# A change to a kernel

A Trainium2 kernel in Tile for eight cores. Each change is traced through the code before it is run; then its result is given, and at the end why.

## The inputs

From the reference program:

~~~python
kernel_name = 'mk_recurrent_d1_jaxref_r8_5989d0'
_drawn_inputs = setup_float32
def setup_float32(seed: int=0):
    np.random.seed(seed)
    _w = jnp.asarray
    def _L0_attn_setup():
        import jax, jax.numpy as jnp
        import numpy as np
        import math
        B, S, DM = (1, 256, 512)
        H, HKV, HD = (32, 8, 128)
        EPS = 1e-06
        NEG_INF = -1e+30
        def _alibi_slopes(n_heads: int) -> np.ndarray:
            start = 2 ** (-2 ** (-(math.log2(n_heads) - 3)))
            return np.array([start * start ** i for i in range(n_heads)], dtype=np.float32)
        def _rmsnorm(t, w):
            tf = t.astype(jnp.float32)
            inv = jax.lax.rsqrt(jnp.mean(tf * tf, axis=-1, keepdims=True) + EPS)
            return (tf * inv * w).astype(t.dtype)
        key = jax.random.key(0)
        ks = jax.random.split(key, 5)
        std = 0.02
        return {'x': jax.random.normal(ks[0], (B, S, DM), dtype=jnp.float32), 'Wq': jax.random.normal(ks[1], (H * HD, DM), dtype=jnp.float32) * std, 'Wk': jax.random.normal(ks[2], (HKV * HD, DM), dtype=jnp.float32) * std, 'Wv': jax.random.normal(ks[3], (HKV * HD, DM), dtype=jnp.float32) * std, 'Wo': jax.random.normal(ks[4], (H * HD, DM), dtype=jnp.float32).T * (std / math.sqrt(2 * 32)), 'q_norm_w': jnp.ones((HD,), dtype=jnp.float32), 'k_norm_w': jnp.ones((HD,), dtype=jnp.float32)}
    _L0_attn_in = _L0_attn_setup()
    def _L0_ffn_setup():
        import jax, jax.numpy as jnp
        import numpy as np
        ALPHA = 32
        R = 16
        SCALING = ALPHA / R
        key = jax.random.key(0)
        k1, k2, k3, k4 = jax.random.split(key, 4)
        B_, S, D = (4, 256, 512)
        H, r, O = (8, R, 512)
        x = jax.random.normal(k1, (B_, S, D), dtype=jnp.float32)
        A = jax.random.normal(k2, (H, r, D), dtype=jnp.float32) * 0.02
        Bm = jax.random.normal(k3, (H, O, r), dtype=jnp.float32) * 0.02
        Wr = jax.random.normal(k4, (H, D), dtype=jnp.float32) * 0.02
        br = jnp.zeros((H,), dtype=jnp.float32)
        return {'x': x, 'A': A, 'B': Bm, 'Wr': Wr, 'br': br}
    _L0_ffn_in = _L0_ffn_setup()
    _d = {'L0_attn_x': _L0_attn_in['x'], 'L0_attn_Wq': _L0_attn_in['Wq'], 'L0_attn_Wk': _L0_attn_in['Wk'], 'L0_attn_Wv': _L0_attn_in['Wv'], 'L0_attn_Wo': _L0_attn_in['Wo'], 'L0_attn_q_norm_w': _L0_attn_in['q_norm_w'], 'L0_attn_k_norm_w': _L0_attn_in['k_norm_w'], 'L0_ffn_A': _L0_ffn_in['A'], 'L0_ffn_B': _L0_ffn_in['B'], 'L0_ffn_Wr': _L0_ffn_in['Wr'], 'L0_ffn_br': _L0_ffn_in['br']}
    _x0 = _d['L0_attn_x']
    _d['L0_attn_x'] = jax.random.normal(jax.random.fold_in(jax.random.key(0), 1), (2, 512, 512), dtype=_x0.dtype)
    del _x0
    return _d
def setup_float32(seed=0):
    import zlib
    import numpy as np
    out = dict(_drawn_inputs(seed))
    spreads = {'L0_attn_q_norm_w': (1.0, 0.6), 'L0_attn_k_norm_w': (1.0, 0.6), 'L0_ffn_br': (0.0, 0.8)}
    factors = {'L0_attn_Wq': 8.0,
     'L0_attn_Wk': 8.0,
     'L0_attn_Wv': 8.0,
     'L0_attn_Wo': 8.0,
     'L0_ffn_A': 8.0,
     'L0_ffn_B': 8.0,
     'L0_ffn_Wr': 8.0}
    for name, (base, spread) in spreads.items():
        noise = np.random.default_rng([zlib.crc32(name.encode()), seed]).standard_normal(out[name].shape)
        drawn = base * np.exp(spread * noise) if base else spread * noise
        out[name] = jnp.asarray(drawn.astype(out[name].dtype))
    for name, factor in factors.items():
        out[name] = (out[name] * factor).astype(out[name].dtype)
    return out
def setup_inputs():
    return {k: jnp.asarray(v).astype(jnp.bfloat16) for k, v in setup_float32(0).items()}
~~~

## The kernel

This version passes the check below.

~~~python
import ml_dtypes
import numpy as np
from concourse import mybir
import concourse.bass as bass
from concourse.libnrt import get_dma_mask_from_physical, logical_to_physical_core_id, PhysicalAddress
BF = mybir.dt.bfloat16
F32 = mybir.dt.float32
AF = mybir.ActivationFunctionType
OP = mybir.AluOpType
AX = mybir.AxisListType
ET = mybir.EngineType
SHIFT = 13.0
GUARD = 68.0 ** 2 / 128.0
ROWMAX = float(np.exp(2.5))
P = 128
def input_shard_spec():
    j = ("core_b", "hbm")
    return {
        "L0_attn_x": ("core_a", None, None),
        "L0_attn_Wq": (j, None),
        "L0_attn_Wk": (j, None),
        "L0_attn_Wv": (j, None),
        "L0_attn_Wo": (None, j),
        "L0_ffn_B": (None, j, None),
    }
def _ranks(arm):
    lg = arm.logical
    base = lg - lg % 8
    return lg % 8, [logical_to_physical_core_id(base + r, arm.node_id_4, trn_type="TRN2") for r in range(8)]
def _engines(src, dst, lo, n):
    m = get_dma_mask_from_physical(src, dst)
    e = [k for k in range(16) if m >> k & 1]
    return sum(1 << k for k in e[lo:lo + n])
class _Plan:
    LAG = 0.13
    def __init__(self, banks):
        self.banks = banks
        self.tasks = {}
    def add(self, name, eng, deps=(), fn=None, take=None, give=(), ready=0.0, extra=0.0):
        opts = eng if isinstance(eng, list) else [eng]
        self.tasks[name] = dict(name=name, opts=opts, deps=tuple(deps), fn=fn, take=take, give=give, ready=ready, extra=extra)
    def solve(self):
        T = self.tasks
        users = {n: [] for n in T}
        for n, t in T.items():
            for d in t["deps"]:
                users[d].append(n)
        rank = {}
        def depth(n):
            if n not in rank:
                t = T[n]
                rank[n] = min(c for _, c in t["opts"]) + t["extra"] + self.LAG + max([depth(u) for u in users[n]], default=0.0)
            return rank[n]
        for n in T:
            depth(n)
        givers = {}
        for n, t in T.items():
            for a in t["give"]:
                givers.setdefault(a, set()).add(n)
        slots = {b: [0.0] * k for b, k in self.banks.items()}
        free, end, used, left, order = {}, {}, {}, set(T), []
        while left:
            cand = []
            for n in left:
                t = T[n]
                if any(d not in end for d in t["deps"]):
                    continue
                base = max([end[d] + self.LAG for d in t["deps"]] + [t["ready"]])
                if t["take"]:
                    if not slots[t["take"]]:
                        continue
                    base = max(base, min(slots[t["take"]]) + self.LAG)
                e, c = min(t["opts"], key=lambda o: max(base, free.get(o[0], 0.0)) + o[1])
                cand.append((max(base, free.get(e, 0.0)), -rank[n], n, e, c))
            assert cand, "no task can start: " + " ".join(sorted(left))
            first = min(c[0] for c in cand)
            best = min(cand)
            same = [c for c in cand if c[3] == best[3] and c[0] <= first + 0.03]
            start, _, n, e, c = min(same, key=lambda c: c[1])
            t = T[n]
            if t["take"]:
                sl = slots[t["take"]]
                sl.remove(min(sl))
                used[n] = t["take"]
            free[e] = start + c
            end[n] = start + c + t["extra"]
            for a in t["give"]:
                givers[a].discard(n)
                if not givers[a]:
                    slots[used[a]].append(max(end[m] for m in T if a in T[m]["give"] and m in end))
            order.append((start, len(order), n, e))
            left.discard(n)
        order.sort()
        self.length = max(end.values())
        return [(n, e) for _, _, n, e in order]
    def issue(self):
        for n, e in self.solve():
            if self.tasks[n]["fn"]:
                self.tasks[n]["fn"](e)
def kernel(tc, ins, outs):
    nc = tc.nc
    out = outs[0]
    x, wq, wk, wv, wo = (ins["L0_attn_" + n] for n in ("x", "Wq", "Wk", "Wv", "Wo"))
    fa, fb, wr, br = (ins["L0_ffn_" + n] for n in ("A", "B", "Wr", "br"))
    qw, kw = ins["L0_attn_q_norm_w"], ins["L0_attn_k_norm_w"]
    pos = np.arange(P)
    rel = pos[None, :] - pos[:, None]
    tab_np = np.zeros((4, P, 2, 4, 4, P), np.float32)
    for c in range(4):
        for i in range(8):
            for d in range(4):
                dd = rel + P * d
                tab_np[c, :, i // 4, d, i % 4, :] = np.where(dd >= 0, np.exp(SHIFT - 2.0 ** (-0.25 * (8 * c + i + 1)) * dd), 0.0)
    tab_t = nc.inline_tensor(tab_np.astype(ml_dtypes.bfloat16), name="decay")
    slope_np = np.zeros((4, P, 8), np.float32)
    for c in range(4):
        for i in range(8):
            slope_np[c, :, i] = 2.0 ** (-0.25 * (8 * c + i + 1)) * P ** 0.5
    slope_t = nc.inline_tensor(slope_np, name="slopes")
    with (
        tc.sbuf_pool(name="cst", bufs=1) as cst,
        tc.sbuf_pool(name="wrk", bufs=4) as wrk,
        tc.sbuf_pool(name="wk8", bufs=8) as wk8,
        tc.sbuf_pool(name="wk2", bufs=2) as wk2,
        tc.sbuf_pool(name="wk20", bufs=12) as wk20,
        tc.psum_pool(name="psR", bufs=2) as psR,
        tc.psum_pool(name="psS", bufs=2) as psS,
        tc.psum_pool(name="psT", bufs=2) as psT,
        tc.psum_pool(name="psV", bufs=2) as psV,
    ):
        xt = cst.tile([P, 4, 512], BF, name="xt")
        xv = x[0].rearrange("(t p) d -> p t d", p=P)
        nc.sync.dma_start(out=xt[:, 0:1, :], in_=xv[:, 0:1, :])
        nc.scalar.dma_start(out=xt[:, 1:2, :], in_=xv[:, 1:2, :])
        nc.sync.dma_start(out=xt[:, 2:3, :], in_=xv[:, 2:3, :])
        nc.scalar.dma_start(out=xt[:, 3:4, :], in_=xv[:, 3:4, :])
        nc.scalar.preload_act_table_set("natural_log_exp_and_others")
        wkn = cst.tile([P, 2, 512], BF, name="wkn")
        nc.sync.dma_start(out=wkn[:], in_=wk[:, :].rearrange("(g p) d -> p g d", p=P))
        wqn = [cst.tile([P, 2, 512], BF, name=f"wqn{i}") for i in range(4)]
        wqv = wq[:, :].rearrange("(i g p) d -> i p g d", i=4, p=P)
        wvn = cst.tile([P, 2, 512], BF, name="wvn")
        qk_w = cst.tile([P, 2], BF, name="qk_w")
        nc.sync.dma_start(out=wqn[0][:], in_=wqv[0])
        nc.sync.dma_start(out=qk_w[:, 0:1], in_=qw[:].rearrange("(p o) -> p o", o=1))
        nc.sync.dma_start(out=qk_w[:, 1:2], in_=kw[:].rearrange("(p o) -> p o", o=1))
        nc.sync.dma_start(out=wqn[1][:], in_=wqv[1])
        nc.sync.dma_start(out=wvn[:], in_=wv[:, :].rearrange("(g p) d -> p g d", p=P))
        pid = nc.sync.partition_id()
        nc.sync.dma_start(out=wqn[2][:], in_=wqv[2])
        dtab = [cst.tile([P, 4, 4, P], BF, name=f"dtab{g}") for g in range(2)]
        tabv = tab_t[bass.ds(pid % 4, 1)].rearrange("o p g d h q -> g (o p) d h q")
        nc.sync.dma_start(out=wqn[3][:], in_=wqv[3])
        nc.sync.dma_start(out=dtab[0][:], in_=tabv[0])
        fan = cst.tile([P, 512], BF, name="fan")
        nc.sync.dma_start(out=fan[:], in_=fa[:, :, :].rearrange("h r d -> (h r) d"))
        wrn = cst.tile([8, 512], BF, name="wrn")
        nc.sync.dma_start(out=wrn[:], in_=wr[:, :])
        brt = cst.tile([P, 8], BF, name="brt")
        nc.sync.dma_start(out=brt[:], in_=br[:].partition_broadcast(P))
        fbn = cst.tile([P, 8, 16], BF, name="fbn")
        nc.sync.dma_start(out=fbn[:], in_=fb[:, :, :].rearrange("h o r -> o h r"))
        won = [cst.tile([P, 2, 1024], BF, name=f"won{i}") for i in range(2)]
        wov = wo[:, :].rearrange("(i g p) d -> i p g d", i=2, p=P)
        for i in range(2):
            nc.sync.dma_start(out=won[i][:], in_=wov[i])
        nc.sync.dma_start(out=dtab[1][:], in_=tabv[1])
        xs = cst.tile([P, 4, P], BF, name="xs")
        nc.sync.dma_start(out=xs[:], in_=xv[:, :, bass.ds((pid % 4) * P, P)])
        slope = cst.tile([P, 8], F32, name="slope")
        nc.sync.dma_start(out=slope[:], in_=slope_t[bass.ds(pid % 4, 1)].rearrange("o p i -> (o p) i"))
        ones = cst.tile([P, P], BF, name="ones")
        nc.vector.memset(ones[:], 1.0)
        warm = cst.tile([P, 512], BF, name="warm")
        nc.vector.memset(warm[:], 0.0)
        epsq = cst.tile([P, 3], F32, name="epsq")
        nc.vector.memset(epsq[:, 0:1], 1e-6)
        nc.vector.memset(epsq[:, 1:2], 1e-5)
        nc.vector.memset(epsq[:, 2:3], P * 1e-6)
        hot = cst.tile([P, 16], BF, name="hot")
        nc.vector.memset(hot[:], 0.0)
        nc.vector.memset(hot[:, 0:16:5], 1.0)
        ident = cst.tile([P, P], BF, name="ident")
        nc.gpsimd.affine_select(out=ident[:], in_=ones[:], pattern=[[1, P]], compare_op=OP.is_equal, fill=0.0, base=0, channel_multiplier=-1)
        vt = cst.tile([P, 4, 2, 129], BF, name="vt")
        nc.gpsimd.memset(vt[:, :, :, 128:129], 1.0)
        wqk = cst.tile([P, 1], F32, name="wqk")
        nc.gpsimd.tensor_tensor(wqk[:], qk_w[:, 0:1], qk_w[:, 1:2], OP.mult)
        wab = cst.tile([P, 1], F32, name="wab")
        gd = cst.tile([P, 2], BF, name="gd")
        nc.gpsimd.memset(gd[:, 0:1], 1.0)
        big = cst.tile([P, 4, 2, 512], BF, name="big")
        recv = cst.tile([P, 4, 4, P], BF, name="recv")
        def warm_up(n):
            for i in range(n):
                ps = psV.tile([P, 512], F32, name="psv")
                nc.tensor.matmul(ps[:], lhsT=ones[:], rhs=warm[:], start=True, stop=True)
        plan = _Plan({"R": 2, "S": 2, "V": 2, "T": 2})
        add = plan.add
        pool = {"R": (psR, "psr"), "S": (psS, "pss"), "V": (psV, "psv"), "T": (psT, "pst")}
        eng = {"dve": nc.vector, "pool": nc.gpsimd}
        bank = {}
        def take(name, tag, shape, dt):
            p, nm = pool[tag]
            bank[name] = p.tile(shape, dt, name=nm)
            return bank[name]
        def copy(e, dst, src):
            if e == "act":
                nc.scalar.copy(dst, src)
            else:
                eng[e].tensor_copy(dst, src)
        EV512 = [("dve", 0.35), ("act", 0.5)]
        EV1024 = [("dve", 0.61), ("act", 0.92)]
        EVF = [("dve", 0.61), ("act", 0.49)]
        st = cst.tile([P, 4, 6], F32, name="st")
        mv = cst.tile([P, 4, 2], F32, name="mv")
        rstd = cst.tile([P, 4], F32, name="rstd")
        xn = cst.tile([P, 4, 512], BF, name="xn")
        xnT = cst.tile([P, 4, 512], BF, name="xnT")
        def ln(t):
            r = rstd[:, t:t + 1]
            def stats(e):
                nc.vector.bn_stats(out=st[:, t, :], in_=xt[:, t, :])
                nc.vector.bn_aggr(out=mv[:, t, :], in_=st[:, t, :])
            def rs(e):
                nc.scalar.activation(out=r, in_=mv[:, t, 1:2], func=AF.Ln, bias=epsq[:, 1:2])
                nc.scalar.activation(out=r, in_=r, func=AF.Exp, scale=-0.5)
            def norm(e):
                nc.vector.tensor_scalar(xn[:, t, :], xt[:, t, :], mv[:, t, 0:1], r, OP.subtract, OP.mult)
            def tr(e):
                ps = take(f"xT{t}", "R", [P, 4, P], BF)
                for c in range(4):
                    nc.tensor.transpose(ps[:, c, :], xn[:, t, c * P:(c + 1) * P], ident[:])
            add(f"st{t}", ("dve", 0.75), fn=stats, ready=2.4 + 0.4 * t)
            add(f"rs{t}", ("act", 0.42), [f"st{t}"], rs)
            add(f"xn{t}", ("dve", 0.33), [f"rs{t}"], norm)
            add(f"xT{t}", ("pe", 0.4), [f"xn{t}"], tr, take="R")
            add(f"xc{t}", EV512, [f"xT{t}"], lambda e: copy(e, xnT[:, :, t * P:(t + 1) * P], bank[f"xT{t}"][:]), give=[f"xT{t}"])
        for t in range(4):
            ln(t)
        XC = [f"xc{t}" for t in range(4)]
        wT = {}
        def weight(nm, nat, ready):
            wT[nm] = cst.tile([P, 2, 4, P], BF, name="wT" + nm)
            def tr(e):
                ps = take("wt" + nm, "T", [P, 2, 4, P], BF)
                for g in range(2):
                    for c in range(4):
                        nc.tensor.transpose(ps[:, g, c, :], nat[:, g, c * P:(c + 1) * P], ident[:])
            add("wt" + nm, ("pe", 0.55), [], tr, take="T", ready=ready)
            add("we" + nm, EV1024, ["wt" + nm], lambda e: copy(e, wT[nm][:], bank["wt" + nm][:]), give=["wt" + nm])
        weight("k", wkn, 4.4)
        weight("q0", wqn[0], 5.2)
        weight("q1", wqn[1], 6.0)
        weight("v", wvn, 6.8)
        weight("q2", wqn[2], 7.6)
        weight("q3", wqn[3], 8.4)
        def project(name, wt, g):
            ps = take(name, "R", [P, 512], F32)
            for c in range(4):
                nc.tensor.matmul(ps[:], lhsT=wt[:, g, c, :], rhs=xnT[:, c, :], start=(c == 0), stop=(c == 3))
        kT = cst.tile([P, 2, 512], BF, name="kT")
        ksq = cst.tile([P, 2, 512], BF, name="ksq")
        ksc = cst.tile([P, 8], F32, name="ksc")
        kmn = cst.tile([P, 1], F32, name="kmn")
        kbad = cst.tile([P, 1], BF, name="kbad")
        flag = cst.tile([P, 1], F32, name="flag")
        rcs = cst.tile([P, 8, 4, 1], F32, name="rcs")
        def guard_row(e):
            nc.vector.tensor_tensor(wab[:], wqk[:], wqk[:], OP.mult)
            nc.vector.tensor_scalar(gd[:, 1:2], wab[:], -1.0, GUARD, OP.mult, OP.add)
        add("gd", ("dve", 0.2), [], guard_row, ready=6.0)
        def key(g):
            add(f"kp{g}", ("pe", 1.07), XC + ["wek"], lambda e: project(f"kp{g}", wT["k"], g), take="R")
            add(f"ksq{g}", ("act", 0.49), [f"kp{g}"], lambda e: nc.scalar.activation(out=ksq[:, g, :], in_=bank[f"kp{g}"][:], func=AF.Square), give=[f"kp{g}"])
            add(f"kT{g}", ("dve", 0.66), [f"kp{g}"], lambda e: nc.vector.tensor_scalar(kT[:, g, :], bank[f"kp{g}"][:], wqk[:], None, OP.mult), give=[f"kp{g}"])
        key(0)
        key(1)
        def k_sums(e):
            pk = take("ks", "S", [P, 8, 2], F32)
            for g in range(2):
                for kb in range(4):
                    nc.tensor.matmul(pk[:, 4 * g + kb, :], lhsT=ksq[:, g, kb * P:(kb + 1) * P], rhs=gd[:], start=True, stop=True)
        def k_scale(e):
            nc.scalar.activation(out=ksc[:], in_=bank["ks"][:, :, 0], func=AF.Ln, scale=1.0, bias=epsq[:, 2:3])
            nc.scalar.activation(out=ksc[:], in_=ksc[:], func=AF.Exp, scale=-0.5)
        def k_bad(e):
            nc.vector.tensor_reduce(kmn[:], bank["ks"][:, :, 1], AX.X, OP.min)
            nc.vector.tensor_scalar(kbad[:], kmn[:], 0.0, None, OP.is_lt)
        def k_count(e):
            nc.tensor.matmul(take("kc", "S", [P, 1], F32)[:], lhsT=ones[:], rhs=kbad[:], start=True, stop=True)
        def k_flag(e):
            nc.vector.tensor_scalar(flag[:], bank["kc"][:], 0.5, None, OP.is_lt)
            nc.vector.tensor_scalar(ksc[:], ksc[:], flag[:], None, OP.mult)
        add("ks", ("pe", 0.25), ["ksq0", "ksq1", "gd"], k_sums, take="S")
        add("kl", ("act", 0.35), ["ks"], k_scale, give=["ks"])
        add("kb", ("dve", 0.3), ["ks"], k_bad, give=["ks"])
        add("kc", ("pe", 0.06), ["kb"], k_count, take="S")
        add("kf", ("dve", 0.3), ["kc", "kl"], k_flag, give=["kc"])
        qT = [cst.tile([P, 4, 512], BF, name=f"qT{g}") for g in range(2)]
        qraw = [cst.tile([P, 4, 512], BF, name=f"qraw{g}") for g in range(2)]
        ivb = [cst.tile([P, 4, 512], F32, name=f"ivb{g}") for g in range(2)]
        iv = [cst.tile([4, 512], F32, name=f"iv{g}") for g in range(2)]
        sqs = {}
        def query(i):
            g, h = i // 4, i % 4
            raw = qraw[g][:, h, :]
            w = f"q{i // 2}"
            def square(e):
                sqs[i] = wk8.tile([P, 512], BF, name="sq")
                eng[e].tensor_tensor(sqs[i][:], raw, raw, OP.mult)
            def qsum(e):
                ps = take(f"qm{4 * g}", "T", [P, 512], F32) if h == 0 else bank[f"qm{4 * g}"]
                nc.tensor.matmul(ps[0:4, :], lhsT=hot[:, 4 * h:4 * h + 4], rhs=sqs[i][:], start=(h == 0), stop=(h == 3))
            add(f"qp{i}", ("pe", 1.07), XC + ["we" + w], lambda e: project(f"qp{i}", wT[w], i % 2), take="R")
            add(f"qc{i}", EVF, [f"qp{i}"], lambda e: copy(e, raw, bank[f"qp{i}"][:]), give=[f"qp{i}"])
            add(f"qs{i}", [("dve", 0.35), ("pool", 1.13)], [f"qc{i}"], square)
            add(f"qm{i}", ("pe", 0.27), [f"qs{i}"] + ([f"qm{i - 1}"] if h else []), qsum, take=None if h else "T")
            add(f"qd{i}", ("sp", 0.75), [f"qn{g}"], lambda e: nc.sync.dma_start(out=ivb[g][:, h, :], in_=iv[g][h:h + 1, :].unsqueeze(1).to_broadcast([1, P, 512])), extra=1.7)
            add(f"qx{i}", ("dve", 0.61), [f"qd{i}"], lambda e: nc.vector.tensor_tensor(qT[g][:, h, :], raw, ivb[g][:, h, :], OP.mult))
        def qnorm(g):
            def fn(e):
                nc.scalar.activation(out=iv[g][:], in_=bank[f"qm{4 * g}"][0:4, :], func=AF.Ln, scale=1.0 / P, bias=epsq[0:4, 0:1])
                nc.scalar.activation(out=iv[g][:], in_=iv[g][:], func=AF.Exp, scale=-0.5)
            add(f"qn{g}", ("act", 1.15), [f"qm{4 * g + 3}"], fn, give=[f"qm{4 * g}"])
        for g in range(2):
            for i in range(4 * g, 4 * g + 4):
                query(i)
            qnorm(g)
        def value(h):
            def fn(e):
                ps = take(f"vp{h}", "R", [P, 2, 2, P], F32)
                for t in range(2):
                    for c in range(4):
                        nc.tensor.matmul(ps[:, t, :, :], lhsT=xnT[:, c, (2 * h + t) * P:(2 * h + t + 1) * P], rhs=wT["v"][:, :, c, :], start=(c == 0), stop=(c == 3))
            add(f"vp{h}", ("pe", 1.1), [f"xc{2 * h}", f"xc{2 * h + 1}", "wev"], fn, take="R")
            add(f"vc{h}", EVF, [f"vp{h}"], lambda e: copy(e, vt[:, 2 * h:2 * h + 2, :, 0:128], bank[f"vp{h}"][:]), give=[f"vp{h}"])
        value(0)
        value(1)
        art = cst.tile([P, 4, 136], BF, name="art")
        fbT = cst.tile([P, P], BF, name="fbT")
        low = cst.tile([P, 4, 136], F32, name="low")
        lg = cst.tile([P, 4, 8], F32, name="lg")
        mx = cst.tile([P, 4], F32, name="mx")
        sm = cst.tile([P, 4], F32, name="sm")
        ls = cst.tile([P, 4, P], BF, name="ls")
        lsT = cst.tile([P, 4, P], BF, name="lsT")
        sg = cst.tile([P, 4, P], F32, name="sg")
        gate = cst.tile([P, 4, P], F32, name="gate")
        def f_w1(e):
            ps = take("fw1", "T", [P, 4, 136], BF)
            for c in range(4):
                nc.tensor.transpose(ps[:, c, 0:128], fan[:, c * P:(c + 1) * P], ident[:])
                nc.tensor.transpose(ps[:, c, 128:136], wrn[:, c * P:(c + 1) * P], ident[0:8, 0:8])
        def f_w2(e):
            nc.tensor.transpose(take("fw2", "T", [P, P], BF)[:], fbn[:].rearrange("p h r -> p (h r)"), ident[:])
        def f_low(h):
            def fn(e):
                ps = take(f"fl{h}", "R", [P, 2, 136], F32)
                for t in range(2):
                    for c in range(4):
                        nc.tensor.matmul(ps[:, t, :], lhsT=xnT[:, c, (2 * h + t) * P:(2 * h + t + 1) * P], rhs=art[:, c, :], start=(c == 0), stop=(c == 3))
            add(f"fl{h}", ("pe", 0.6), XC + ["fw1c"], fn, take="R")
            add(f"flc{h}", [("dve", 0.35), ("act", 0.3)], [f"fl{h}"], lambda e: copy(e, low[:, 2 * h:2 * h + 2, :], bank[f"fl{h}"][:]), give=[f"fl{h}"])
        def f_r1(e):
            nc.vector.tensor_tensor(lg[:], low[:, :, 128:136], brt[:].unsqueeze(1).to_broadcast([P, 4, 8]), OP.add)
            nc.vector.tensor_reduce(mx[:], lg[:], AX.X, OP.max)
            nc.vector.tensor_tensor(lg[:], lg[:], mx[:].unsqueeze(2).to_broadcast([P, 4, 8]), OP.subtract)
        def f_r3(e):
            nc.vector.tensor_reduce(sm[:], lg[:], AX.X, OP.add)
            nc.vector.reciprocal(sm[:], sm[:])
            nc.vector.tensor_tensor(lg[:], lg[:], sm[:].unsqueeze(2).to_broadcast([P, 4, 8]), OP.mult)
        def f_r4(e):
            for t in range(4):
                nc.gpsimd.tensor_tensor(ls[:, t, :].rearrange("p (h r) -> p h r", h=8), low[:, t, 0:128].rearrange("p (h r) -> p h r", h=8), lg[:, t, :].unsqueeze(2).to_broadcast([P, 8, 16]), OP.mult)
        def f_s(e):
            ps = take("fs", "T", [P, 4, P], BF)
            for t in range(4):
                nc.tensor.transpose(ps[:, t, :], ls[:, t, :], ident[:])
        def f_g(e):
            ps = take("fg", "R", [P, 4, P], F32)
            for t in range(4):
                nc.tensor.matmul(ps[:, t, :], lhsT=lsT[:, t, :], rhs=fbT[:], start=True, stop=True)
        def f_g2(e):
            nc.scalar.activation(out=sg[:], in_=sg[:], func=AF.Exp)
            nc.scalar.activation(out=sg[:], in_=sg[:], func=AF.Ln, bias=1.0)
            nc.scalar.activation(out=sg[:], in_=sg[:], func=AF.Exp, scale=-1.0)
        add("fw1", ("pe", 0.35), [], f_w1, take="T", ready=11.5)
        add("fw1c", EV512, ["fw1"], lambda e: copy(e, art[:], bank["fw1"][:]), give=["fw1"])
        add("fw2", ("pe", 0.07), [], f_w2, take="T", ready=12.5)
        add("fw2c", [("dve", 0.14), ("act", 0.2)], ["fw2"], lambda e: copy(e, fbT[:], bank["fw2"][:]), give=["fw2"])
        f_low(0)
        f_low(1)
        add("fr1", ("dve", 0.6), ["flc0", "flc1"], f_r1)
        add("fr2", ("act", 0.15), ["fr1"], lambda e: nc.scalar.activation(out=lg[:], in_=lg[:], func=AF.Exp))
        add("fr3", ("dve", 0.6), ["fr2"], f_r3)
        add("fr4", ("pool", 1.45), ["fr3"], f_r4)
        add("fs", ("pe", 0.27), ["fr4"], f_s, take="T")
        add("fsc", EV512, ["fs"], lambda e: copy(e, lsT[:], bank["fs"][:]), give=["fs"])
        add("fg", ("pe", 0.27), ["fsc", "fw2c"], f_g, take="R")
        add("fg1", ("dve", 0.61), ["fg"], lambda e: nc.vector.tensor_scalar(sg[:], bank["fg"][:], -16.0, 40.0, OP.mult, OP.min))
        add("fg2", ("act", 1.6), ["fg1"], f_g2)
        add("fg3", ("dve", 0.66), ["fg2"], lambda e: nc.vector.scalar_tensor_tensor(gate[:], bank["fg"][:], 16.0, sg[:], OP.mult, OP.mult), give=["fg"])
        woT = cst.tile([P, 8, 512], BF, name="woT")
        def wo_t(hh):
            def fn(e):
                ps = take(f"wo{hh}", "T", [P, 2, 4, P], BF)
                for h in range(2):
                    for o in range(4):
                        col = (2 * hh + h) * P
                        nc.tensor.transpose(ps[:, h, o, :], won[o // 2][:, o % 2, col:col + P], ident[:])
            add(f"wo{hh}", ("pe", 0.55), [], fn, take="T", ready=15.5)
            add(f"woc{hh}", EV1024, [f"wo{hh}"], lambda e: copy(e, woT[:, 2 * hh:2 * hh + 2, :], bank[f"wo{hh}"][:].rearrange("p h o q -> p h (o q)")), give=[f"wo{hh}"])
        for hh in range(4):
            wo_t(hh)
        attnT = [cst.tile([P, 8, P], BF, name=f"attnT{qb}") for qb in range(4)]
        pes, pds, ans = {}, {}, {}
        def tile_of(g, qb, kb):
            u, n = f"{g}{qb}", f"{g}{qb}{kb}"
            def sc(e):
                ps = take("s" + n, "S", [P, 4, P], F32)
                nc.tensor.matmul(ps[:], lhsT=kT[:, g, kb * P:(kb + 1) * P], rhs=qT[g][:, :, qb * P:(qb + 1) * P], start=True, stop=True)
            def ex(e):
                pes[n] = wk8.tile([P, 4, P], BF, name="pe")
                nc.scalar.activation(out=pes[n][:], in_=bank["s" + n][:], func=AF.Exp, scale=ksc[:, 4 * g + kb:4 * g + kb + 1])
            def mul(e):
                pds[n] = wk20.tile([P, 4, P], BF, name="pd")
                eng[e].tensor_tensor(pds[n][:], pes[n][:], dtab[g][:, qb - kb, :, :], OP.mult)
            def av(i):
                def fn(e):
                    a = take(f"a{i}{u}0", "V", [P, 2, 129], F32) if kb == 0 else bank[f"a{i}{u}0"]
                    for h in range(2):
                        nc.tensor.matmul(a[:, h, :], lhsT=pds[n][:, 2 * i + h, :], rhs=vt[:, kb, g, :], start=(kb == 0 and h == 0), stop=(kb == qb and h == 1))
                return fn
            add("s" + n, ("pe", 0.27), [f"qx{4 * g + h}" for h in range(4)] + [f"kT{g}"], sc, take="S")
            add("e" + n, ("act", 0.58), ["s" + n, "kf"], ex, give=["s" + n])
            add("m" + n, [("dve", 0.35), ("pool", 1.13)], ["e" + n], mul, ready=10.5 if g == 0 else 17.0)
            for i in range(2):
                add(f"a{i}{n}", ("pe", 0.14), ["m" + n, "vc0", "vc1"] + ([f"a{i}{u}{kb - 1}"] if kb else []), av(i), take=None if kb else "V")
        def unit(g, qb):
            u = f"{g}{qb}"
            def norm(i):
                def fn(e):
                    if u not in ans:
                        ans[u] = wk8.tile([P, 4, P], BF, name="an")
                    a = bank[f"a{i}{u}0"]
                    rc = rcs[:, 4 * g + qb, 2 * i:2 * i + 2, :]
                    nc.vector.reciprocal(rc, a[:, :, 128:129])
                    nc.vector.tensor_tensor(ans[u][:, 2 * i:2 * i + 2, :], a[:, :, 0:128], rc.to_broadcast([P, 2, P]), OP.mult)
                return fn
            def tr(e):
                pt = take("t" + u, "T", [P, 4, P], BF)
                for h in range(4):
                    nc.tensor.transpose(pt[:, h, :], ans[u][:, h, :], ident[:])
            for kb in range(qb + 1):
                tile_of(g, qb, kb)
            for i in range(2):
                add(f"n{i}{u}", ("dve", 0.48), [f"a{i}{u}{qb}"], norm(i), give=[f"a{i}{u}0"])
            add("t" + u, ("pe", 0.27), ["n0" + u, "n1" + u], tr, take="T")
            add("c" + u, EV512, ["t" + u], lambda e: copy(e, attnT[qb][:, 4 * g:4 * g + 4, :], bank["t" + u][:]), give=["t" + u])
        for g in range(2):
            for qb in (3, 2, 1, 0):
                unit(g, qb)
        def o_proj(qb):
            take(f"o{qb}", "R", [P, 512], F32)
            o_mm(qb)
        def o_mm(qb):
            po = bank[f"o{qb}"]
            for h in range(8):
                nc.tensor.matmul(po[:], lhsT=attnT[qb][:, h, :], rhs=woT[:, h, :], start=(h == 0), stop=(h == 7))
        def evac(qb):
            part = wrk.tile([P, 512], BF, name="part")
            nc.scalar.copy(part[:], bank[f"o{qb}"][:])
            return part
        for qb in (3, 2):
            add(f"o{qb}", ("pe", 2.1), ["c0%d" % qb, "c1%d" % qb] + [f"woc{i}" for i in range(4)], lambda e, qb=qb: o_proj(qb), take="R")
        def scatter(cc, qb, part):
            for arm in tc.SwitchCoreId([ET.Pool], n=512):
                r, ph = _ranks(arm)
                b, j = r // 4, r % 4
                ts = []
                for o in range(4):
                    pa = PhysicalAddress.from_phys(ph[4 * b + o])
                    ts.append(bass.RemoteDMATransfer(
                        dma_engine_mask=_engines(ph[r], ph[4 * b + o], 4 * o, 4),
                        srcs=[part[:, o * P:(o + 1) * P]],
                        dsts=[bass.Dst(recv[:, qb, j, :], rid=pa.rid, pnc=pa.pnc, write_sem=cc.sems[qb].sem)]))
                cc.remote_dma_fused(ts)
        def gather(cc, qb):
            cc.wait_inc(cc.sems[qb], 16, acquire=[recv[:, qb, :, :]])
            f0 = wrk.tile([P, 2, P], F32, name="f0")
            nc.vector.tensor_tensor(f0[:], recv[:, qb, 0:2, :], recv[:, qb, 2:4, :], OP.add)
            f1 = wrk.tile([P, P], F32, name="f1")
            nc.vector.tensor_tensor(f1[:], f0[:, 0, :], f0[:, 1, :], OP.add)
            nc.vector.tensor_tensor(f1[:], f1[:], gate[:, qb, :], OP.mult)
            fin = wrk.tile([P, P], BF, name="fin")
            nc.vector.tensor_tensor(fin[:], f1[:], xs[:, qb, :], OP.add)
            s_ga = cc.sems[4 + qb]
            for arm in tc.SwitchCoreId([ET.Pool], n=512):
                r, ph = _ranks(arm)
                b, j = r // 4, r % 4
                pa = PhysicalAddress.from_phys(ph[0])
                cc.remote_dma_fused([bass.RemoteDMATransfer(
                    dma_engine_mask=_engines(ph[r], ph[0], 0, 8),
                    srcs=[fin[:]],
                    dsts=[bass.Dst(big[:, qb, b, j * P:(j + 1) * P], rid=pa.rid, pnc=pa.pnc, write_sem=s_ga.sem)])])
            for arm in tc.SwitchCoreId([ET.Pool, ET.SP], n=512):
                if arm.logical % 8 == 0:
                    cc.wait_inc(s_ga, 64, acquire=[big[:, qb, :, :]])
                    nc.sync.dma_start(out=out[:, qb * P:(qb + 1) * P, :].rearrange("b p d -> p b d"), in_=big[:, qb, :, :])
        gm = cst.tile([P, 1], F32, name="gm")
        gbad = cst.tile([P, 1], BF, name="gbad")
        redo = cst.tile([P, 1], mybir.dt.int32, name="redo")
        def g_rows(e):
            nc.vector.tensor_reduce(gm[:], rcs[:].rearrange("p a b c -> p (a b c)"), AX.X, OP.max)
            nc.vector.tensor_scalar(gbad[:], gm[:], ROWMAX, None, OP.is_gt)
        def g_count(e):
            nc.tensor.matmul(take("gc", "S", [P, 1], F32)[:], lhsT=ones[:], rhs=gbad[:], start=True, stop=True)
        def g_redo(e):
            nc.vector.tensor_scalar(redo[:], bank["gc"][:], flag[:], -0.5, OP.subtract, OP.is_gt)
        add("gr", ("dve", 0.25), [f"n{i}{g}{qb}" for i in range(2) for g in range(2) for qb in range(4)], g_rows)
        add("gc", ("pe", 0.06), ["gr"], g_count, take="S")
        add("gi", ("dve", 0.15), ["gc"], g_redo, give=["gc"])
        def exact():
            inv = float(P) ** -0.5
            kn = wk2.tile([P, 2, 512], BF, name="kn")
            for g in range(2):
                ss = psS.tile([P, 512], F32, name="pss")
                nc.tensor.matmul(ss[:], lhsT=ones[:], rhs=ksq[:, g, :], start=True, stop=True)
                kv = wk2.tile([P, 512], F32, name="kv")
                nc.scalar.activation(out=kv[:], in_=ss[:], func=AF.Ln, scale=1.0 / P, bias=epsq[:, 0:1])
                nc.scalar.activation(out=kv[:], in_=kv[:], func=AF.Exp, scale=-0.5)
                nc.vector.tensor_tensor(kn[:, g, :], kT[:, g, :], kv[:], OP.mult)
            rel = wk2.tile([P, 512], F32, name="rel")
            nc.gpsimd.iota(rel[:], pattern=[[1, 512]], base=0, channel_multiplier=-1, allow_small_or_imprecise_dtypes=True)
            mask = wk2.tile([P, P], F32, name="mask")
            nc.gpsimd.memset(mask[:], 0.0)
            nc.gpsimd.affine_select(out=mask[:], in_=mask[:], pattern=[[-1, P]], compare_op=OP.is_ge, fill=-1.0e30, base=0, channel_multiplier=1)
            for qb in (3, 2, 1, 0):
                n = (qb + 1) * P
                for h in range(8):
                    g = h // 4
                    ps = psS.tile([P, 512], F32, name="pss")
                    nc.tensor.matmul(ps[:, 0:n], lhsT=qT[g][:, h % 4, qb * P:n], rhs=kn[:, g, 0:n], start=True, stop=True)
                    t = wk2.tile([P, 512], F32, name="t")
                    nc.vector.scalar_tensor_tensor(t[:, 0:n], rel[:, 0:n], slope[:, h:h + 1], ps[:, 0:n], OP.mult, OP.add)
                    nc.vector.tensor_tensor(t[:, qb * P:n], t[:, qb * P:n], mask[:], OP.add)
                    mx1 = wk2.tile([P, 3], F32, name="mx1")
                    nc.vector.tensor_reduce(mx1[:, 0:1], t[:, 0:n], AX.X, OP.max)
                    nc.vector.tensor_scalar(mx1[:, 0:1], mx1[:, 0:1], -inv, None, OP.mult)
                    p = wk2.tile([P, 512], BF, name="p")
                    nc.scalar.activation(out=p[:, 0:n], in_=t[:, 0:n], func=AF.Exp, scale=inv, bias=mx1[:, 0:1], accum_out=mx1[:, 1:2])
                    nc.vector.reciprocal(mx1[:, 2:3], mx1[:, 1:2])
                    nc.vector.tensor_scalar(p[:, 0:n], p[:, 0:n], mx1[:, 2:3], None, OP.mult)
                    pt = psT.tile([P, 4, P], BF, name="pst")
                    for kb in range(qb + 1):
                        nc.tensor.transpose(pt[:, kb, :], p[:, kb * P:(kb + 1) * P], ident[:])
                    pT = wk2.tile([P, 4, P], BF, name="pT")
                    nc.vector.tensor_copy(pT[:, 0:qb + 1, :], pt[:, 0:qb + 1, :])
                    o = psV.tile([P, P], F32, name="psv")
                    for kb in range(qb + 1):
                        nc.tensor.matmul(o[:], lhsT=vt[:, kb, g, 0:128], rhs=pT[:, kb, :], start=(kb == 0), stop=(kb == qb))
                    nc.scalar.copy(attnT[qb][:, h, :], o[:])
            for qb in (3, 2):
                o_mm(qb)
        ALL = {ET.Activation, ET.DVE, ET.PE, ET.Pool, ET.SP}
        with tc.manual_schedule(engines=ALL):
            warm_up(6)
            plan.issue()
        run = nc.values_load(redo[0:1, 0:1], engines=[ET.PE, ET.Activation, ET.DVE, ET.Pool], min_val=0, max_val=1)
        with tc.If(run > 0):
            exact()
        with tc.collective(replica_groups=[list(range(8))], shared_outs=[recv[:], big[:]], sems=8) as cc:
            scatter(cc, 3, evac(3))
            scatter(cc, 2, evac(2))
            o_proj(1)
            gather(cc, 3)
            scatter(cc, 1, evac(1))
            o_proj(0)
            gather(cc, 2)
            scatter(cc, 0, evac(0))
            gather(cc, 1)
            gather(cc, 0)
~~~

## The check

Each version is built for the chip and then run in the instruction-level simulator with its race detector on. The run must end, and the outputs must be finite and agree with the reference within bounds. A version can fail by a data race, a semaphore race, a deadlock, NaN or inf, wrong values, a read of memory that it has not written, or a refusal by the build. The simulator fills memory that was never written with NaN and refuses most reads of bytes that still belong to an earlier tile. Tile gives a tile its slot at its first write; tiles of one tag take their slots in the order in which the code first writes them, while other ready work may be reordered; a deadlock over slots is found when the kernel is built.

## Change 1, to the kernel above

~~~diff
--- before.py
+++ after.py
@@ -462,7 +462,7 @@
             for qb in (3, 2, 1, 0):
                 unit(g, qb)
         def o_proj(qb):
-            take(f"o{qb}", "R", [P, 512], F32)
+            take(f"o{qb}", "R" if qb > 1 else "V", [P, 512], F32)
             o_mm(qb)
         def o_mm(qb):
             po = bank[f"o{qb}"]
@@ -470,10 +470,10 @@
                 nc.tensor.matmul(po[:], lhsT=attnT[qb][:, h, :], rhs=woT[:, h, :], start=(h == 0), stop=(h == 7))
         def evac(qb):
             part = wrk.tile([P, 512], BF, name="part")
-            nc.scalar.copy(part[:], bank[f"o{qb}"][:])
+            copy("act" if qb % 2 else "dve", part[:], bank[f"o{qb}"][:])
             return part
-        for qb in (3, 2):
-            add(f"o{qb}", ("pe", 2.1), ["c0%d" % qb, "c1%d" % qb] + [f"woc{i}" for i in range(4)], lambda e, qb=qb: o_proj(qb), take="R")
+        for qb in (3, 2, 1, 0):
+            add(f"o{qb}", ("pe", 2.1), ["c0%d" % qb, "c1%d" % qb] + [f"woc{i}" for i in range(4)], lambda e, qb=qb: o_proj(qb), take="R" if qb > 1 else "V")
         def scatter(cc, qb, part):
             for arm in tc.SwitchCoreId([ET.Pool], n=512):
                 r, ph = _ranks(arm)
@@ -485,7 +485,8 @@
                         dma_engine_mask=_engines(ph[r], ph[4 * b + o], 4 * o, 4),
                         srcs=[part[:, o * P:(o + 1) * P]],
                         dsts=[bass.Dst(recv[:, qb, j, :], rid=pa.rid, pnc=pa.pnc, write_sem=cc.sems[qb].sem)]))
-                cc.remote_dma_fused(ts)
+                cc.remote_dma_fused(ts, local_sem=cc.sems[8])
+                cc.wait_inc(cc.sems[8], 16, acquire_for_writing=[part[:]])
         def gather(cc, qb):
             cc.wait_inc(cc.sems[qb], 16, acquire=[recv[:, qb, :, :]])
             f0 = wrk.tile([P, 2, P], F32, name="f0")
@@ -503,7 +504,8 @@
                 cc.remote_dma_fused([bass.RemoteDMATransfer(
                     dma_engine_mask=_engines(ph[r], ph[0], 0, 8),
                     srcs=[fin[:]],
-                    dsts=[bass.Dst(big[:, qb, b, j * P:(j + 1) * P], rid=pa.rid, pnc=pa.pnc, write_sem=s_ga.sem)])])
+                    dsts=[bass.Dst(big[:, qb, b, j * P:(j + 1) * P], rid=pa.rid, pnc=pa.pnc, write_sem=s_ga.sem)])], local_sem=cc.sems[8])
+                cc.wait_inc(cc.sems[8], 8, acquire_for_writing=[fin[:]], block_collective=(qb == 0))
             for arm in tc.SwitchCoreId([ET.Pool, ET.SP], n=512):
                 if arm.logical % 8 == 0:
                     cc.wait_inc(s_ga, 64, acquire=[big[:, qb, :, :]])
@@ -561,7 +563,7 @@
                     for kb in range(qb + 1):
                         nc.tensor.matmul(o[:], lhsT=vt[:, kb, g, 0:128], rhs=pT[:, kb, :], start=(kb == 0), stop=(kb == qb))
                     nc.scalar.copy(attnT[qb][:, h, :], o[:])
-            for qb in (3, 2):
+            for qb in (3, 2, 1, 0):
                 o_mm(qb)
         ALL = {ET.Activation, ET.DVE, ET.PE, ET.Pool, ET.SP}
         with tc.manual_schedule(engines=ALL):
@@ -570,14 +572,8 @@
         run = nc.values_load(redo[0:1, 0:1], engines=[ET.PE, ET.Activation, ET.DVE, ET.Pool], min_val=0, max_val=1)
         with tc.If(run > 0):
             exact()
-        with tc.collective(replica_groups=[list(range(8))], shared_outs=[recv[:], big[:]], sems=8) as cc:
-            scatter(cc, 3, evac(3))
-            scatter(cc, 2, evac(2))
-            o_proj(1)
-            gather(cc, 3)
-            scatter(cc, 1, evac(1))
-            o_proj(0)
-            gather(cc, 2)
-            scatter(cc, 0, evac(0))
-            gather(cc, 1)
-            gather(cc, 0)
+        with tc.collective(replica_groups=[list(range(8))], shared_outs=[recv[:], big[:]], sems=9) as cc:
+            for qb in (3, 2, 1, 0):
+                scatter(cc, qb, evac(qb))
+            for qb in (3, 2, 1, 0):
+                gather(cc, qb)
~~~

### Trace

1. The hunks, in order.
 - `o_proj`: the output of blocks 1 and 0 moves from tag "R" (psR, `psr`) to "V" (psV, `psv`), shape [128,512] F32, one bank.
 - `evac`: odd qb on ScalarE, even qb on VectorE; PSUM `o{qb}` into `part`.
 - The plan gains tasks `o1`, `o0` with take "V".
 - `scatter`: `local_sem=cc.sems[8]` and a wait of 16 on it, `acquire_for_writing=[part[:]]`.
 - `gather`: `local_sem=cc.sems[8]` and a wait of 8, with `block_collective=(qb == 0)`.
 - `exact`: `o_mm` for four blocks.
 - The collective has 9 semaphores; all scatters come first, then all gathers.

2. PSUM slots. psV holds two slots of [P,512] F32, one bank each. In the plan, "V" users are `a{i}{u}0`: 16 takes, each given back by `n{i}{u}`. `o1` and `o0` take V and never give. Could the planner run out? `o1` depends on `c01` and `c11`, `o0` on `c00` and `c10`. If `o1` is issued before all attention units are done, one V slot remains for the rest; if `o0` is also issued early, none remains and the rest starve, giving the assert "no task can start".

3. When can that happen? `o1` needs `c11`, unit (g=1, qb=1); `o0` needs unit (1,0). Code order of units is 3,2,1,0, but the planner chooses by start time and rank. Units of g=1 with lower qb have fewer tiles. If units 11 and 10 finish before 13 and 12 have taken their V slots, both slots would be gone. `o3` and `o2` likewise hold both R slots for ever, so the same hazard exists there: R users are projections, `fl`, `fg`, `xT`. Those passed because the `c1x` dependencies come last and all R takes (fg included) were over.

4. Ranking for V among g=1 units. Rank of `s13·` tiles: unit 13 has a chain a(0..3), n, t, c, o3 (2.1). Unit 10 has a chain of one a, n, t, c, o0 (2.1). At change 1 all four blocks end in a 2.1 task, so longer chains have greater rank: `a0130` above `a0120` above `a0110` above `a0100`. Scores `s130` have the largest rank and all become ready at once after the `qx4..7`. PE serves the highest rank among those startable within 0.03, so 13 goes first, then 12 and 11 interleaved by rank: `s130`, `s131`/`s120`, and so on.

5. V is taken by `a{i}{u}0`, after `m{u}0`. Unit 13 takes both slots by `a0130`, `a1130`, and gives them at `n013`, `n113`, after `a·133`. Next the two `a·120`, whose `m120` is ready by then, then 11, then 10. For `o1` to take a V slot it needs n011, n111, t11, c11: 0.27+0.35 plus lags after the slots are freed. By then the two slots freed by `n·11` are taken by `a·100`, whose `m100` is a single tile, ready by then if its score was issued. After `n·10`, slots are free for `o1` and `o0`, with all 16 a-takes done. Even if `o1` takes a slot before one of unit 10's takes, the other slot suffices serially: `a0100` then `n010`, then `a1100`. Only `o0` in V before another unit's take starves, and `o0` needs unit 10 complete.

6. Could unit 10 precede 12 or 11 in V? Candidates with the earliest start win; `a·100` is startable only if `m100` is done. Lower rank makes `s100` late: S slots are 2, freed by ScalarE `e` tasks at 0.58 each, so PE has contending S candidates at each slot release and picks the highest rank. `s100` therefore comes among the last. The starving order would need two V slots taken by both o's with units pending. So no starvation by the rank order. The residual risk is that the exact schedule is not formed here.

7. The builder's slots versus the plan's. Tile tags are first written in code order, here the plan's issue order under manual schedule. A new `psv` tile waits until one of the two slots is free. `warm_up` uses psV six times, finished early. With a-pairs, `n` of the earlier tile precedes. If `o1` is first written after the a-takes, it waits on slots of `a·10`, whose `n` tasks are issued earlier. A mismatch could occur if the slots freed do not alternate; the planner removes `min(sl)`, and the builder allocates from a free pool, so no cycle arises since each take comes after some give in the issue order.

8. `exact`, inside the If, allocates `psV.tile` as `o`, `psS` and `psT`. Are psV slots free? Now `o1` and `o0` occupy both psV slots: both are written in the plan before `exact`, then read by `evac` after it, and `o_mm(1)`, `o_mm(0)` rewrite them inside. In `exact`:
 `o = psV.tile([P, P], F32, name="psv")`.
 The tag: the name `psv` is the same, the pool has two bufs, both held by live tiles whose last access (`evac(1)`, `evac(0)`) comes later in the program. The new `psv` tile's first write is the matmul inside the If. It needs a slot, released only after the accessors of `o1` or `o0` finish: `evac`, which comes after the If. The If is scheduled as a discrete unit, and `evac` reads what `o_mm(1)` and `o_mm(0)` write inside it, so `evac` cannot go before its end.

9. Does anything close this? In the passing code only `o3` and `o2` were live across the If, both in psR, and `exact` uses psS, psT and psV but never psR. `o_proj(1)` took an "R" slot after `evac(3)`. That separation is exactly what the change undoes: the only hunk inside `exact` widens the `o_mm` loop and leaves `o` in psV. `run` being 0 at run time does not help, since slots are given at the build; the code of the If is traced and scheduled in any case.
 Could `o1` be released at its last access before the If? No: `o_mm(1)` in `exact` and `evac(1)` both read `bank["o1"]`, after the first `psv` of `exact`. All of psV's two slots are thus pinned. The 32 tiles `o` have no slot: a cycle `o` → release of `o1` → `evac(1)` → end of If → `o`.

10. The other hunks, briefly. `sems[8]`: four scatters each wait 16 = 4 transfers × 4 engines; each gather adds 8 engines, waited 8. Whether the increments equal the engine count rests on an unprinted contract; existing counts agree: recv waits 16 = 4 senders × 4, and 64 = 8 × 8 on `s_ga`. The shared semaphore is issued with each wait directly after its own send, so no two sends are outstanding if waits consume in order. `part` and `fin` use wrk with 4 bufs, four tiles each. The VectorE copy from PSUM is legal, as VectorE reads PSUM per the Trainium skill's "PSUM — Partial Sum Buffer"; `part` is bf16 in SBUF. `evac(2)` reads bank `o2` while no matmul writes that tile.

11. Weighing. The planner's V order probably holds, and the semaphores balance. The decisive point is step 8: two live psV tiles across `exact`, which allocates from psV with two bufs. It holds on every schedule and is met when the kernel is built, before any simulation. The forecast is a slot deadlock reported by the build.

Verdict before the run: it deadlocks (chance of passing: 5 in 100).

### Result

The version deadlocked.

~~~text
concourse.bass_interp.DeadlockException: Deadlock detected!
Tile pd_685 (needed by I-686, InstTensorTensor from kernel.py::428) is waiting for a slot of tag 'pd' (without tag= or offset=, a tile's tag is its name) of pool 'wk20' (bufs=12); all of that tag's slots are held by pd_589, pd_598, pd_613, pd_622, pd_633, pd_639, pd_645, pd_653, pd_661, pd_667, pd_673, pd_679.
If the tiles on a line above must be live at the same time, raise bufs= for their tag or give some of them another tag.
Core 0, ins I-691, InstMatmult from kernel.py::433 deadlocked waiting for instruction I-686, InstTensorTensor from kernel.py::428 to complete in instruction I-691
Core 0, ins I-692, InstMatmult from kernel.py::433 deadlocked waiting for instruction I-686, InstTensorTensor from kernel.py::428 to complete in instruction I-692
Core 0, ins I-692, InstMatmult from kernel.py::433 deadlocked waiting for instruction I-691, InstMatmult from kernel.py::433 to start in instruction I-692
Core 0, ins I-694, InstTensorTensor from kernel.py::428 deadlocked waiting for instruction I-686, InstTensorTensor from kernel.py::428 to start in instruction I-694
Core 0, ins I-696, InstMatmult from kernel.py::422 deadlocked waiting for instruction I-692, InstMatmult from kernel.py::433 to start in instruction I-696
Core 0, ins I-698, InstReciprocal from kernel.py::448 deadlocked waiting for instruction I-691, InstMatmult from kernel.py::433 to complete in instruction I-698
Core 0, ins I-698, InstReciprocal from kernel.py::448 deadlocked waiting for instruction I-692, InstMatmult from kernel.py::433 to complete in instruction I-698
Core 0, ins I-698, InstReciprocal from kernel.py::448 deadlocked waiting for instruction I-694, InstTensorTensor from kernel.py::428 to start in instruction I-698
Core 0, ins I-699, InstTensorTensor from kernel.py::449 deadlocked waiting for instruction I-698, InstReciprocal from kernel.py::448 to complete in instruction I-699
[cut]
~~~

## Trying a fix

The message names `pd_685`, written by I-686 in `mul`, with all 12 slots of `wk20` held. The new tasks `o1` and `o0` change the ranks, hence the issue order, and `_Plan` counts PSUM slots but no `pd` slots. Thirteen `pd` tiles are now outstanding. On PE, I-691 and I-692 need I-686 and likely stand ahead of the readers that would free a holder; the list is cut. The units write 2 x (4+3+2+1) = 20 tiles, so 20 slots suffice in any order. That adds 8 KiB per partition to roughly 205 of 208; one buffer in `wk2`, used only by `exact`, returns about 10.5 KiB. A smaller count would again rest on the order. The same slip in PSUM stands at step 8: `o` in `exact` needs `psV`, so it moves to `psS`.

~~~diff
--- before.py
+++ after.py
@@ -122,6 +122,6 @@
         tc.sbuf_pool(name="wrk", bufs=4) as wrk,
         tc.sbuf_pool(name="wk8", bufs=8) as wk8,
-        tc.sbuf_pool(name="wk2", bufs=2) as wk2,
-        tc.sbuf_pool(name="wk20", bufs=12) as wk20,
+        tc.sbuf_pool(name="wk2", bufs=1) as wk2,
+        tc.sbuf_pool(name="wk20", bufs=20) as wk20,
         tc.psum_pool(name="psR", bufs=2) as psR,
         tc.psum_pool(name="psS", bufs=2) as psS,
@@ -560,5 +560,5 @@
                     pT = wk2.tile([P, 4, P], BF, name="pT")
                     nc.vector.tensor_copy(pT[:, 0:qb + 1, :], pt[:, 0:qb + 1, :])
-                    o = psV.tile([P, P], F32, name="psv")
+                    o = psS.tile([P, P], F32, name="pss")
                     for kb in range(qb + 1):
                         nc.tensor.matmul(o[:], lhsT=vt[:, kb, g, 0:128], rhs=pT[:, kb, :], start=(kb == 0), stop=(kb == qb))
~~~

Twenty slots for twenty `pd` tiles leave no wait on that tag, and `exact` no longer asks for a `psv` slot while `o1` and `o0` hold both. Each `wk2` tile is last read before its tag's next first write, so one buffer suffices, and the SBUF total falls. Open risks are the eight `pe` slots, also unknown to the planner, and the counts on `cc.sems[8]`. Passing is more likely than not. Chance of passing: 74 in 100.

The patched version passed the check.

The run confirms that the patched build finds slots and passes the check; it was not run on a chip. The patch cures the fault for the check. The `psS` and `wk2` hunks were not tested alone. One `wk2` buffer gives up overlap inside `exact`. What stands ahead of the holders' readers was a guess at left-out lines. The planner still leaves `pe` uncounted, with 20 tiles over 8 slots.

## Why change 1 failed

An instruction that needs a tile still waiting for a slot must not stand, in its engine's fixed order, ahead of the reads that would free one. The rule comes from the message and from `tc.manual_schedule`, which keeps the order of `solve()`. Before the change nothing counted these slots either: only the issue order of that plan, without `o1` and `o0`, kept twelve enough.

On a chip. The build stops while the instructions are being ordered, so no program exists and nothing reaches a chip.

The trace in hindsight. Right outcome, wrong cause: steps 8, 9 and 11 blame psV in `exact`, but the tag reported is `pd`, which no step counts.

Step 11's "The decisive point is step 8" is false: the reported stop is over the SBUF slots of `wk20`. Step 10's "so no two sends are outstanding" is false: `wait_inc` executes nothing by default, and of the eight waits on `sems[8]` only the one in `gather` with `qb == 0` blocks. Step 9's "both read" is wrong for `o_mm(1)`, which writes that bank. Its "never psR" holds only for new tiles: `o_mm(3)` and `o_mm(2)` in `exact` write the psR tiles of `o3` and `o2`.

Steps 4 to 6 guess the planner's order; step 10 also leans on an unprinted semaphore contract. The psV pin was not run by itself, so its doubt stays open. The patched version does not have it: `o` is now `psS.tile([P, P], F32, name="pss")`.

To carry over. When tasks are added to a hand-written planner that fixes every engine's order, check each rotating pool its tasks write, SBUF tags included: the planner counts a take and a give that match `bufs`, or `bufs` covers every tile of the tag, or the final order is seen to place the reads that free a slot ahead of whatever waits for it, as it must for `pe` here. New tasks change ranks and can overrun a tag the planner never counted.
